# A change to a kernel

A Trainium2 kernel in raw Bass for eight cores. Each change is traced through the code before it is run; then its result is given, and at the end why.

## The inputs

From the reference program:

~~~python
kernel_name = 'mk_decoder_postln_d2_seqx_r4_b2a90a'
~~~

The reference program's inputs, by name, type and shape, before any split over the cores:

~~~text
x: float32 [4, 512, 256]
ctx_1024: float32 [4, 64, 256]
mask_Bx1xSxS2_bf0: bool [4, 1, 512, 64]
L0_attn_W_qkv: float32 [256, 768]
L0_attn_b_qkv: float32 [768]
L0_attn_W_out: float32 [256, 256]
L0_attn_b_out: float32 [256]
L0_xattn_Wq: float32 [256, 256]
L0_xattn_bq: float32 [256]
L0_xattn_Wk: float32 [256, 256]
L0_xattn_bk: float32 [256]
L0_xattn_Wv: float32 [256, 256]
L0_xattn_bv: float32 [256]
L0_xattn_Wo: float32 [256, 256]
L0_xattn_bo: float32 [256]
L0_ffn_routing_W: float32 [8, 256]
L0_ffn_expert_bias: float32 [8]
L0_ffn_sW1: float32 [256, 128]
L0_ffn_sb1: float32 [128]
L0_ffn_sW2: float32 [128, 256]
L0_ffn_sb2: float32 [256]
L0_ffn_rW1: float32 [8, 256, 128]
L0_ffn_rb1: float32 [8, 128]
L0_ffn_rW2: float32 [8, 128, 256]
L0_ffn_rb2: float32 [8, 256]
L1_attn_W: float32 [768, 256]
L1_attn_b: float32 [768]
L1_xattn_q_w: float32 [256, 256]
L1_xattn_q_b: float32 [256]
L1_xattn_k_w: float32 [256, 256]
L1_xattn_k_b: float32 [256]
L1_xattn_v_w: float32 [256, 256]
L1_xattn_v_b: float32 [256]
L1_xattn_o_w: float32 [256, 256]
L1_xattn_o_b: float32 [256]
L1_ffn_w_router: float32 [256, 8]
L1_ffn_w1: float32 [8, 256, 512]
L1_ffn_w3: float32 [8, 256, 512]
L1_ffn_w2: float32 [8, 512, 256]
L1_ffn_sw1: float32 [256, 512]
L1_ffn_sw3: float32 [256, 512]
L1_ffn_sw2: float32 [512, 256]
~~~

## The kernel

This version passes the check below. Parts that the changes do not touch are left out, as marked.

~~~python
from contextlib import ExitStack
import concourse.bass as bass
from concourse import mybir
F32 = mybir.dt.float32
F32R = mybir.dt.float32r
BF16 = mybir.dt.bfloat16
U8 = mybir.dt.uint8
U32 = mybir.dt.uint32
ALU = mybir.AluOpType
ACT = mybir.ActivationFunctionType
AX = mybir.AxisListType
P = 128
CORES = 8
B, S, D = 4, 512, 256
NT, KC = S // P, D // P
H, DH = 16, 16
SK = 64
NE = 8
HID1 = 512
HB1 = HID1 // P
EPS = 1e-5
# ... lines 22 to 24 left out
HALF = S // 2
HN = HALF // P
# ... lines 27 to 35 left out
SCALE_X = float(DH) ** -0.5
GONE = -3e38
CH = HB1 * (NE + 1)
NR, N13, N2, NM = 6, 4, 3, 3
GATES_AT = 6
AHEAD, BEHIND = 3, 3
# ... lines 42 to 81 left out
HALF_EVENTS = {
# ... lines 83 to 92 left out
    "dve_masked": {"x_sm": 2 * HN, "e_u": NE + 1},
    "dve_shifted": {"x_sub": 2 * HN, "e_ev": NE + 2},
# ... lines 95 to 97 left out
HALF_DMAS = "x_in xt_in".split()
SEMS = """w_c w_c2 w_bc w_aq w_akv w_rows w_rows2 w_o w_b w_d ctx_in pen_in f0_in pen cast setup a_pad a_one a_bias dve_own0 dve_own1 dve_owna
a_tq a_tkv a_qr a_kr a_q2 a_kt a_k2 a_vt a_v a_s a_mx a_nt a_qm a_st a_ex a_keep a_pv a_ot a_sa a_sp a_sat
c_tp c_ct c_k c_v c_kb0 c_kc c_kb1 c_vb
d_s d_mx d_ex d_vn d_out ln3_ag ln3_ep ln3_rs ln3_done dve_own
# ... lines 103 to 109 stand in the diff
            return ctx.enter_context(nc.sbuf_tensor(name, shape, dt))
        W = sb("W", [P, W_ALL])
        BR = sb("BR", [P, R_ALL])
        BC = sb("BC", [P, C_ALL])
        K = sb("K", [P, K_ALL])
        b2 = sb("b2", [NE, D])
# ... lines 116 to 118 left out
        fbuf = sb("fbuf", [P, NE + 1, 512])
# ... lines 120 to 125 left out
        raw2 = fbuf[:].rearrange("p a b -> p (a b)")[:, NR * 512:NR * 768].rearrange("p (n b) -> p n b", b=D)
        w13h, w13l = sb("w13h", [P, N13, 512], F32R), sb("w13l", [P, N13, 512], F32R)
        w2h, w2l = sb("w2h", [P, N2, D], F32R), sb("w2l", [P, N2, D], F32R)
        hmh, hml = sb("hmh", [P, NM, HALF], F32R), sb("hml", [P, NM, HALF], F32R)
        XTh, XTl = sb("XTh", [P, KC, HALF], F32R), sb("XTl", [P, KC, HALF], F32R)
        def both(name, shape, dt=F32):
            return [sb(f"{name}{h}", shape, dt) for h in range(2)]
        X, XT = both("X", [P, HN, D]), both("XT", [P, KC, HALF])
# ... lines 134 to 145 left out
        v_d = otok
# ... lines 147 to 154 left out
        ex = [r[:].rearrange("p (j s) -> p j s", j=HN) for r in r_d]
        hsF = r_c[1][:, 0:2 * HALF].rearrange("p (n s) -> p n s", n=2)
        hmF = r_c[1][:, 2 * HALF:5 * HALF].rearrange("p (n s) -> p n s", n=NM)
# ... lines 158 to 165 left out
        stats, mv = both("stats", [P, HN, 6]), both("mv", [P, HN, 2])
        veps, rstd = both("veps", [P, HN]), both("rstd", [P, HN])
# ... lines 168 to 171 left out
        cmb, cmbT = both("cmb", [P, HN, NE]), both("cmbT", [NE, HALF])
# ... lines 173 to 176 left out
        psum = ctx.enter_context(nc.psum_tensor("psum", [P, 8, 512], F32))
        bank = [psum[:, i, :] for i in range(8)]
# ... lines 179 to 194 left out
        f_w13 = [ctx.enter_context(nc.semaphore(f"f_w13_{i}")) for i in range(NR)]
        f_w2 = [ctx.enter_context(nc.semaphore(f"f_w2_{i}")) for i in range(NR)]
# ... lines 197 to 203 left out
            return BR[:, a:b]
        def col(name):
            a, b = CO[name]
            return BC[:, a:b]
        def const(name):
            a, b = KO[name]
            return K[:, a:b]
        ident = const("ident")
        class Own:
            def __init__(self, engine, sem):
                self.engine, self.sem, self.n = engine, sem, 0
            def mark(self, instruction):
                self.n += 1
                instruction.then_inc(self.sem, 1)
            def wait(self):
                self.engine.wait_ge(self.sem, self.n)
        with nc.Block() as block:
            @block.sync
            def _(sp):
                def load_first(c):
                    if c >= NR:
                        sp.wait_ge(s["f_13l"], c - NR + 1)
                    sp.dma_start(raw13[:, c % NR], experts[c, :, 0:512]).then_inc(f_w13[c % NR], 16)
                def load_second(c):
                    if c >= NR:
                        sp.wait_ge(s["f_2l"], c - NR + 1)
                    sp.dma_start(raw2[:, c % NR], experts[c, :, 512:768]).then_inc(f_w2[c % NR], 16)
                def load_weights(first, end, done):
                    a, b = WO[first][0], WO[end][0] if end else W_ALL
                    sp.dma_start(W[:, a:b], weights[:, a:b]).then_inc(s[done], 16)
                for h in range(2):
                    sp.dma_start(XT[h][:], xt[:, h * HALF:(h + 1) * HALF].rearrange("(k p) s -> p k s", p=P))\
                        .then_inc(group[h]["xt_in"], 16)
                    if h == 0:
                        load_weights("a_q", "a_kv", "w_aq")
                        sp.dma_start(BC[:, :], cols).then_inc(s["w_bc"], 16)
                        sp.dma_start(K[:, 0:K_FIRST], consts[:, 0:K_FIRST]).then_inc(s["w_c"], 16)
                        load_weights("a_kv", "x0_k", "w_akv")
                sp.dma_start(K[:, K_FIRST:], consts[:, K_FIRST:]).then_inc(s["w_c2"], 16)
                early = RO["x0_v"][1]
                for h in range(2):
                    sp.dma_start(X[h][:], x[h * HALF:(h + 1) * HALF].rearrange("(t p) d -> p t d", p=P))\
                        .then_inc(group[h]["x_in"], 16)
                    if h == 0:
                        sp.dma_start(BR[:, 0:early], rows[0:early].partition_broadcast(P)).then_inc(s["w_rows"], 16)
                        sp.dma_start(ctok[:, :], ctx_in).then_inc(s["ctx_in"], 16)
                        load_weights("x0_k", "a_o", "w_b")
                load_weights("a_o", "d_q", "w_o")
                sp.dma_start(mask8[:], mask.rearrange("(t p) k -> p t k", p=P)).then_inc(s["pen_in"], 16)
                sp.dma_start(BR[:, early:], rows[early:].partition_broadcast(P)).then_inc(s["w_rows2"], 16)
                sp.dma_start(fbuf[:], f0).then_inc(s["f0_in"], 16)
                sp.dma_start(b2[:, :], b2rows).then_inc(s["f0_in"], 16)
                load_weights("d_q", None, "w_d")
                for h in range(2):
                    sp.wait_ge(*at(h, "e_y", NE + 1))
                for c in range(CH + AHEAD + 1):
                    if c < CH:
# ... lines 261 to 269 stand in the diff
                def feature_major(dst, wt, m0, rhs):
                    for k in range(KC):
                        last = mm(dst, wt[:, k, m0:m0 + P], rhs[:, k, :], start=(k == 0), stop=(k == KC - 1))
                    return last
                def token_major(dst, src, t, wt):
                    for k in range(KC):
                        last = mm(dst, src[:, k, t * P:(t + 1) * P], wt[:, k, :], start=(k == 0), stop=(k == KC - 1))
# ... lines 277 to 347 left out
                def hide_later(group_, i):
# ... lines 349 to 352 left out
                    mm(bank[n % RING][:, P * g:P * (g + 1)], identb[:], causalb[:], start=False, stop=True,
                       skip_group_check=True).then_inc(s["a_s"], 1)
# ... lines 355 to 368 left out
                def turn_maxima(t):
                    pe.wait_ge(s["a_mx"], HPT * NJ * (t + 1))
                    if t == 0:
                        pe.wait_ge(s["a_qr"], NT)
                    elif t >= 2:
                        pe.wait_ge(s["a_sat"], t - 1)
                    tr(bank[3][:, 0:P], nm[t % 2][:], ident).then_inc(s["a_nt"], 1)
                def shifted(t, kb_, i, fill_first=False):
# ... lines 377 to 381 left out
                    elif m == 0:
                        pe.wait_ge(s["a_v"], NT)
# ... lines 384 to 424 left out
                def half(h):
                    m_, g = M[h], group[h]
                    def turn(src, done):
# ... lines 428 to 430 left out
                        last.then_inc(g[done], 1)
# ... lines 432 to 452 left out
                    else:
                        pe.wait_ge(s["a_ot"], NT)
# ... lines 455 to 458 left out
                    for blk in range(KC):
                        if blk:
                            yield
                        feature_major(m_[blk][:, 0:HALF], w("x0_q"), blk * P, XT[h]).then_inc(g["x_q"], 1)
# ... lines 463 to 465 left out
                    for u in range(2 * HN):
                        t, k = divmod(u, 2)
                        for i in range(4):
                            last = mm(m_[i][:, u * P:(u + 1) * P], qT[h][32 * i:32 * i + 32, k, t * P:(t + 1) * P],
                                      kb[0][32 * i:32 * i + 32, k, 2 * i:2 * i + 2, :], start=(u == 0), stop=True,
                                      skip_group_check=True)
# ... lines 472 to 514 left out
                    for e in range(NE + 2):
                        if e <= NE:
# ... lines 517 to 522 left out
                            feature_major(m_[e % 2][:, 0:HALF], fbuf[:, e, 0:D].rearrange("p (k n) -> p k n", k=KC),
                                          0, XT[h]).then_inc(g["e_h"], 1)
# ... lines 525 to 541 left out
                    pe.wait_ge(*at(h, "e_ev", NE))
# ... lines 543 to 548 left out
                    pe.wait_ge(*at(h, "e_ev", NE + 2))
# ... lines 550 to 602 left out
                def keep_warm(n, spare=bank[3]):
                    for _ in range(n):
                        mm(spare[:, :], identb[:], causalb[:].unsqueeze(1).to_broadcast([P, 4, P]), start=True, stop=True)
                for j in range(NT):
# ... lines 607 to 612 left out
                    for o in range(2):
                        for k in range(KC):
                            last = mm(bank[j][:, o * HALF:(o + 1) * HALF], kT[h][:, k, t * P:(t + 1) * P], qT[o][:, k, :],
                                      start=(k == 0), stop=(k == KC - 1))
                    last.then_inc(s["d_s"], 1)
                keep_warm(3, bank[5])
                for j in range(NT):
                    h, tk = divmod(j, HN)
                    pe.wait_ge(s["d_ex"], j + 1)
                    pe.wait_ge(s["d_vn"], j + 1)
# ... lines 623 to 629 stand in the diff
                    last = tr(bank[5][:, k * P:k * P + QW], X[0][0:QW, 0, k * P:(k + 1) * P], ident[0:QW, 0:QW])
                last.then_inc(s["xt4_ps"], 1)
                pe.wait_ge(s["xt4_a"], 1)
                for n, name in enumerate(("x1_q", "x1_qs")):
                    for blk in range(KC):
                        for k in range(KC):
                            last = mm(bank[6][:, (2 * n + blk) * QW:(2 * n + blk + 1) * QW],
                                      w(name)[:, k, blk * P:(blk + 1) * P], XT[0][:, k, 0:QW],
                                      start=(k == 0), stop=(k == KC - 1))
                last.then_inc(s["w_q"], 1)
                mm(bank[7][:, :], identb[:], windowb[:].unsqueeze(1).to_broadcast([P, 8, SK]), start=True, stop=False)
# ... lines 641 to 645 left out
                keep_warm(12)
                pe.wait_ge(s["w_ex"], 1)
                for pr in range(4):
                    last = tr(bank[5][:, pr * P:(pr + 1) * P], pb[0][:, 0, pr * P:(pr + 1) * P], ident)
                last.then_inc(s["w_tp"], 1)
                pe.wait_ge(s["w_pt"], 1)
                for k in range(KC):
                    for pr in range(4):
                        to = (4 * k + pr) * 2 * (DH + 1)
# ... lines 655 to 661 stand in the diff
                last.then_inc(s["w_op"], 1)
                pe.wait_ge(s["w_oa"], 1)
                for k in range(KC):
                    last = mm(bank[5][0:QW, 0:D], OT[0][:, k, 0:QW], w("x1_o")[:, k, :], start=(k == 0), stop=(k == KC - 1))
# ... lines 666 to 689 stand in the diff
                    (lh, ll), (rh, rl) = lhs, rhs
                    mm(dst, lh, rh, start=start, stop=False, skip_group_check=True)
                    mm(dst, ll, rh, start=False, stop=False, skip_group_check=True)
                    return mm(dst, lh, rl, start=False, stop=stop, skip_group_check=True)
                for k in range(CH + BEHIND):
                    if k < CH:
                        pe.wait_ge(s["f_13l"], k + 1)
                        if k >= 4:
                            pe.wait_ge(s["f_m"], k - 3)
                        if k == 0:
                            last = first_chunk()
                        for n in range(2 if k else 0):
                            for kc in range(KC):
                                w_at = slice((2 * n + kc) * P, (2 * n + kc + 1) * P)
                                last = split(FH[k % 4][:, n * HALF:(n + 1) * HALF],
                                             (w13h[:, k % N13, w_at], w13l[:, k % N13, w_at]),
# ... lines 706 to 713 stand in the diff
                                          start=(kc == 0), stop=(kc == KC - 1))
                        last.then_inc(s["q_lg"], 1)
# ... lines 716 to 732 stand in the diff
                def key_side(t):
                    act.wait_ge(s["a_kt"], t + 1)
                    A(K2[t], KT[t], ACT.Identity, bias=const("kones"), scale=const("krows")).then_inc(s["a_k2"], 1)
                def value_side(t):
                    act.wait_ge(s["a_vt"], t + 1)
                    act.wait_ge(s["a_one"], NT)
                    A(V2[t][:, :, :, 0:DH].rearrange("p g i e -> p (g i) e"),
                      bank[4 + t][:, :].rearrange("p (n e) -> p n e", e=2 * DH)[:, :, DH:2 * DH], ACT.Copy)\
# ... lines 741 to 749 left out
                def turned_sums(t):
                    act.wait_ge(s["a_sp"], t + 1)
                    src = bank[5 if t == NT - 1 else 3][:, P:(KC + 1) * P].rearrange("p (k s) -> p k s", k=KC)
                    A(XT[t // HN][:, :, (t % HN) * P:(t % HN + 1) * P], src, ACT.Copy).then_inc(s["a_sat"], 1)
                def half(h):
                    m_, g = M[h], group[h]
                    def turned(dst, ps, done):
                        act.wait_ge(*at(h, ps))
                        A(dst[:, 0, :], m_[2][:, 0:HALF], ACT.Copy).then_inc(g[done], 1)
# ... lines 759 to 769 left out
                    for blk in range(KC):
# ... lines 771 to 773 left out
                        A(qT[h][:, blk, :], m_[blk][:, 0:HALF], ACT.Identity, bias=col("x0_q")[:, blk:blk + 1],
                          scale=SCALE_X).then_inc(g["x_qt"], 1)
                    for u in range(2 * HN + 1):
# ... lines 777 to 783 left out
                        if u >= 1:
# ... lines 785 to 789 left out
                            A(ptb[h][:, b_ % 2, :], m_[b_ % 2][:, :], ACT.Copy).then_inc(g["x_pt"], 1)
# ... lines 791 to 794 left out
                    for e in range(NE + 1):
# ... lines 796 to 802 left out
                        if e == 0:
                            yield
                            act.wait_ge(*at(h, "g_a"))
                            A(ga[h][:, 1], ga[h][:, 0], ACT.Exp).then_inc(g["g_e"], 1)
                            yield
                            act.wait_ge(*at(h, "g_b1"))
                            A(ga[h][:, 4], ga[h][:, 2], ACT.Ln).then_inc(g["g_l"], 1)
                    yield
                    turned(XT[h], "xt3_ps", "xt3_a")
                    for blk in range(KC):
                        yield
                        act.wait_ge(*at(h, "d_qk", KC))
                        A(qT[h][:, blk, :], m_[0][:, blk * HALF:(blk + 1) * HALF], ACT.Identity,
                          bias=col("d_q")[:, blk:blk + 1], scale=1.0 / D).then_inc(g["d_q"], 1)
# ... lines 817 to 832 left out
                def split_first(c):
                    act.wait_ge(f_w13[c % NR], 16 * (c // NR + 1))
                    if c >= N13:
                        act.wait_ge(s["f_h"], c - N13 + 1)
                    A(w13h[:, c % N13], raw13[:, c % NR], ACT.Copy).then_inc(s["f_13h"], 1)
                def split_second(c):
                    act.wait_ge(f_w2[c % NR], 16 * (c // NR + 1))
                    if c >= N2:
                        act.wait_ge(s["f_y"], c - N2 + 1)
                    A(w2h[:, c % N2], raw2[:, c % NR], ACT.Copy).then_inc(s["f_2h"], 1)
                for c in range(AHEAD):
                    split_first(c)
                for j in range(NT):
                    h, t = divmod(j, HN)
                    act.wait_ge(s["d_mx"], j + 1)
                    A(ex[h][:, t, :], bank[j][:, :], ACT.Exp, bias=nmax[0][:, j:j + 1],
                      accum_out=rsum[0][:, j:j + 1]).then_inc(s["d_ex"], 1)
                act.wait_ge(s["xt4_ps"], 1)
                A(XT[0][:, :, 0:QW], bank[5][:, 0:KC * P].rearrange("p (k q) -> p k q", k=KC)[:, :, 0:QW], ACT.Copy)\
                    .then_inc(s["xt4_a"], 1)
                act.wait_ge(s["w_sub"], 1)
# ... lines 854 to 871 stand in the diff
                        if c >= NM:
                            act.wait_ge(s["f_y"], c - NM + 1)
                        A(hmh[:, c % NM, :], hmF[:, c % NM, :], ACT.Copy).then_inc(s["f_hh"], 1)
                    if k == GATES_AT:
                        act.wait_ge(s["q_a"], 1)
# ... lines 877 to 884 stand in the diff
                nought = pool.to_reg(0.0)
                def query_side(t):
                    pool.wait_ge(s["a_qr"], t + 1)
                    pool.tensor_tensor(Q2[t], QR[t % 2], qside[:], ALU.add).then_inc(s["a_q2"], 1)
                def keys_and_values(t):
                    pool.wait_ge(s["a_kr"], t + 1)
                    pool.tensor_tensor(KT[t].rearrange("p (r c) -> p r c", c=H), KR[t % 2].rearrange("p (r c) -> p r c", c=H),
                                       col("a_kv").unsqueeze(1).to_broadcast([P, HT, H]), ALU.add).then_inc(s["a_kt"], 1)
# ... lines 893 to 898 left out
                def half(h):
                    g = group[h]
                    def rsqrt(st):
                        pool.wait_ge(*at(h, f"ln{st}_ag"))
                        pool.tensor_scalar(veps[h][:], mv[h][:, :, 1], EPS, None, ALU.add).then_inc(g[f"ln{st}_ep"], 1)
                        pool.wait_ge(*at(h, f"ln{st}_ep"))
                        pool.tensor_tensor(rstd[h][:], veps[h][:], expo[:, 0:HN], ALU.pow).then_inc(g[f"ln{st}_rs"], 1)
                    def add_bias(st, name):
                        if st:
                            pool.wait_ge(*at(h, f"xt{st}_ps"))
                        else:
                            pool.wait_ge(group[h]["x_in"], 16)
                        pool.wait_ge(s["w_rows2" if st else "w_rows"], 16)
                        pool.tensor_tensor(X[h][:], X[h][:], row(name).unsqueeze(1).to_broadcast([P, HN, D]), ALU.add)\
                            .then_inc(g[f"x_bias{st}"], 1)
# ... lines 914 to 920 left out
                    rsqrt(0)
# ... lines 922 to 924 left out
                    rsqrt(1)
                    yield
                    add_bias(2, "f0_o")
                    yield
                    pool.wait_ge(*at(h, "g_c"))
                    pool.tensor_tensor(ga[h][:, 6], ga[h][:, 5], expo[:, 4:5].unsqueeze(1).to_broadcast([P, HN, NE]),
# ... lines 931 to 941 stand in the diff
                pool.wait_ge(s["w_c"], 16)
                pool.tensor_tensor(qside[:].rearrange("p (g r c) -> p g r c", g=NJ, c=H),
                                   col("a_q").unsqueeze(1).unsqueeze(1).to_broadcast([P, NJ, TR, H]),
                                   const("qside").unsqueeze(2).unsqueeze(3).to_broadcast([P, NJ, TR, H]), ALU.add)\
                    .then_inc(s["a_bias"], 1)
                pool.wait_ge(s["a_bias"], 1)
                for t in range(NT):
# ... lines 949 to 953 left out
                interleave("pool", half)
                def rest_of_first(c):
                    pool.wait_ge(s["f_13h"], c + 1)
                    pool.tensor_tensor(w13l[:, c % N13], raw13[:, c % NR], w13h[:, c % N13].bitcast(F32), ALU.subtract)\
# ... lines 958 to 964 stand in the diff
                    .then_inc(s["x1_bias"], 1)
                def rest_of_second(c):
# ... lines 967 to 979 stand in the diff
                def statistics(h, own):
                    own.wait()
                    for t in range(HN):
                        own.mark(V.bn_stats(stats[h][:, t, :], X[h][:, t, :]))
                    own.wait()
                    for t in range(HN):
                        last = V.bn_aggr(mv[h][:, t, :], stats[h][:, t, :])
                    return last
                def normalise(h, t):
                    return V.tensor_scalar(X[h][:, t, :], X[h][:, t, :], mv[h][:, t, 0:1], rstd[h][:, t:t + 1],
                                           ALU.subtract, ALU.mult)
                def pick(h, own):
# ... lines 992 to 994 left out
                    own.wait()
# ... lines 996 to 998 left out
                    own.wait()
                    own.mark(V.tensor_copy(ixf[h][:], ix[h][:]))
                    yield
                    own.wait()
# ... lines 1003 to 1006 left out
                    own.wait()
                def context():
# ... lines 1009 to 1011 left out
                    V.tensor_scalar(pen[:], mask8[:], GONE, 10.0, ALU.mult, ALU.mult).then_inc(s["pen"], 1)
# ... lines 1013 to 1018 left out
                    for blk in range(KC):
                        V.scalar_tensor_tensor(kr[:, 0, blk], kbank(1, blk), col("x1_k")[:, blk:blk + 1], rk[:, 0:SK],
                                               ALU.add, ALU.mult).then_inc(s["c_kc"], 1)
                        V.scalar_tensor_tensor(kr[:, 1, blk], kbank(2, blk), col("x1_ks")[:, blk:blk + 1],
                                               rk[:, SK:2 * SK], ALU.add, ALU.mult).then_inc(s["c_kc"], 1)
# ... lines 1024 to 1029 left out
                    V.tensor_tensor(kr[:, 2], kr[:, 0], kr[:, 1], ALU.add).then_inc(s["c_kc"], 1)
                    v.wait_ge(s["c_kc"], 5)
                    for blk in range(KC):
                        yield
                        V.tensor_tensor(kb[1][:, blk], kr[:, 2, blk].unsqueeze(1).to_broadcast([P, 8, SK]), blkmask,
                                        ALU.mult).then_inc(s["c_kb1"], 1)
# ... lines 1036 to 1045 left out
                def prepare():
                    v.wait_ge(s["w_bc"], 16)
                    V.tensor_scalar_mul(col("x0_q"), col("x0_q"), SCALE_X).then_inc(s["cast"], 1)
                    V.tensor_scalar_mul(col("d_q"), col("d_q"), 1.0 / D).then_inc(s["cast"], 1)
# ... lines 1050 to 1085 left out
                def attended_out(t):
# ... lines 1087 to 1089 left out
                    attn_own.wait()
                    V.tensor_tensor(SA[t % 2][:].rearrange("p (c e) -> p c e", e=DH), OTM[t % 2][:, :, 0:DH],
                                    over.to_broadcast([P, H, DH]), ALU.mult).then_inc(s["a_sa"], 1)
                attn_own = Own(v, s["dve_owna"])
                def half(h):
                    m_, g = M[h], group[h]
                    own = Own(v, s[f"dve_own{h}"])
                    def turned(dst, ps, done):
                        v.wait_ge(*at(h, ps))
                        V.tensor_copy(dst[:, 1, :], m_[3][:, 0:HALF]).then_inc(g[done], 1)
                    def add_result(done, bias):
                        v.wait_ge(*at(h, done))
                        v.wait_ge(*at(h, bias))
                        own.mark(V.tensor_tensor(X[h][:], m_[0][:, :].rearrange("p (t d) -> p t d", t=HN), X[h][:], ALU.add))
                    def norm_in(st):
                        statistics(h, own).then_inc(g[f"ln{st}_ag"], 1)
                    def norm_out(st):
                        v.wait_ge(*at(h, f"ln{st}_rs"))
                        for t in range(HN):
                            last = normalise(h, t)
                        last.then_inc(g[f"ln{st}_done"], 1)
# ... lines 1111 to 1135 left out
                    for u in range(2 * HN):
# ... lines 1137 to 1139 left out
                        V.tensor_tensor(sc[h][:, u].rearrange("p (i a) k -> p i a k", a=2),
                                        psum[:, 4 * h:4 * h + 4, u * P:(u + 1) * P].rearrange("p i (a k) -> p i a k", a=2),
                                        pen[:, HN * h + u // 2, :].unsqueeze(1).unsqueeze(1).to_broadcast([P, 4, 2, SK]),
                                        ALU.add).then_inc(g["x_sm"], 1)
                    for u in range(2 * HN):
# ... lines 1145 to 1149 left out
                        own.wait()
                        V.tensor_tensor(sc[h][:, u], sc[h][:, u], mx.unsqueeze(2).to_broadcast([P, 8, SK]), ALU.subtract)\
                            .then_inc(g["x_sub"], 1)
                    for t in range(HN):
# ... lines 1154 to 1158 left out
                        own.wait()
                        V.tensor_tensor(otok[h][:, t, :].rearrange("p (h e) -> p h e", e=DH), sums[:, :, 0:DH],
                                        over.to_broadcast([P, H, DH]), ALU.mult).then_inc(g["x_on"], 1)
# ... lines 1162 to 1173 left out
                    V.tensor_tensor(lg[h][:], m_[0][:, 0:HN * NE].rearrange("p (t e) -> p t e", e=NE),
                                    row("f0_r").unsqueeze(1).to_broadcast([P, HN, NE]), ALU.add).then_inc(g["g_ls"], 1)
                    v.wait_ge(*at(h, "g_ls"))
                    V.scalar_tensor_tensor(ga[h][:, 0], lg[h][:], -1.0, lg[h][:], ALU.mult, ALU.min).then_inc(g["g_a"], 1)
                    for _ in pick(h, own):
                        pass
                    def gate():
# ... lines 1181 to 1183 left out
                        V.tensor_scalar(G[:, 2], G[:, 1], 1.0, None, ALU.add).then_inc(g["g_b1"], 1)
                        v.wait_ge(*at(h, "g_b1"))
                        own.mark(V.tensor_scalar(G[:, 3], G[:, 2], -1.0, None, ALU.add))
                        own.wait()
                        own.mark(V.tensor_scalar(G[:, 5], G[:, 3], 0.0, None, ALU.is_equal))
                        own.mark(V.tensor_scalar(G[:, 6], G[:, 3], 1e-30, None, ALU.max))
                        own.wait()
                        own.mark(V.reciprocal(G[:, 3], G[:, 6]))
                        own.mark(V.tensor_tensor(G[:, 7], G[:, 5], G[:, 1], ALU.mult))
                        own.wait()
                        own.mark(V.tensor_tensor(G[:, 5], G[:, 3], G[:, 1], ALU.mult))
                        own.wait()
# ... lines 1196 to 1198 left out
                        own.wait()
                        own.mark(V.tensor_tensor(G[:, 6], G[:, 3], G[:, 7], ALU.add))
                        own.wait()
                        V.scalar_tensor_tensor(G[:, 5], lg[h][:], 0.0, G[:, 6], ALU.max, ALU.add).then_inc(g["g_c"], 1)
                        own.mark(V.tensor_tensor(G[:, 3], oh[h][:, 0], oh[h][:, 1], ALU.add))
                        own.wait()
                    def gate_end():
                        yield
                        v.wait_ge(*at(h, "g_p"))
                        V.tensor_tensor(cmb[h][:], ga[h][:, 6], ga[h][:, 3], ALU.mult).then_inc(g["g_cmb"], 1)
                        v.wait_ge(*at(h, "g_cmb"))
                        own.mark(V.tensor_scalar(ga[h][:, 7], cmb[h][:], 0.5, None, ALU.mult))
                        own.wait()
# ... lines 1212 to 1224 left out
                    for e in range(NE + 2):
                        if e <= NE:
                            yield
                            v.wait_ge(*at(h, "e_s", e + 1))
                            V.scalar_tensor_tensor(hx[h][:, e % 2, :], ht[h][:, e % 2, :], 1.0, hx[h][:, e % 2, :],
                                                   ALU.add, ALU.mult).then_inc(g["e_u"], 1)
# ... lines 1231 to 1240 left out
                    V.tensor_copy(cmbT[h][:], m_[1][0:NE, 0:HALF]).then_inc(g["e_ct"], 1)
                    yield
                    leave(NE + 1)
                    v.wait_ge(*at(h, "e_ev", NE + 2))
# ... lines 1245 to 1249 left out
                    for blk in range(KC):
                        yield
                        v.wait_ge(*at(h, "d_qk", 2 * KC))
                        V.tensor_scalar(kT[h][:, blk, :], m_[1][:, blk * HALF:(blk + 1) * HALF], col("d_k")[:, blk:blk + 1],
                                        None, ALU.add).then_inc(g["d_k"], 1)
                    yield
                    v.wait_ge(*at(h, "d_v"))
                    V.tensor_tensor(v_d[h][:], m_[2][:, :].rearrange("p (t d) -> p t d", t=HN),
                                    row("d_v").unsqueeze(1).to_broadcast([P, HN, D]), ALU.add).then_inc(g["d_va"], 1)
# ... lines 1259 to 1265 left out
                for t in range(2):
                    turn_queries(t)
                    turn_keys(t)
                    if t == 0:
                        v.wait_ge(s["w_c"], 16)
                        V.tensor_copy(identb[:], ident).then_inc(s["cast"], 1)
# ... lines 1272 to 1299 left out
                def over_sum(j):
                    h, t = divmod(j, HN)
                    v.wait_ge(s["d_ex"], j + 1)
                    own.mark(V.reciprocal(rinv[0][:, j:j + 1], rsum[0][:, j:j + 1]))
                    v.wait_ge(*at(h, "d_va"))
                    own.wait()
                    V.tensor_scalar(v_d[h][:, t, :], v_d[h][:, t, :], rinv[0][:, j:j + 1], None, ALU.mult)\
                        .then_inc(s["d_vn"], 1)
                for j in range(NT + 2):
                    if j < NT:
                        v.wait_ge(s["d_s"], j + 1)
# ... lines 1311 to 1325 stand in the diff
                    for blk in range(KC):
                        own.mark(V.scalar_tensor_tensor(qwa[:, n, blk, :], bank[6][:, (2 * n + blk) * QW:(2 * n + blk + 1) * QW],
                                                        col(name)[:, blk:blk + 1], rq[:, n * QW:(n + 1) * QW],
                                                        ALU.add, ALU.mult))
                own.wait()
# ... lines 1331 to 1342 stand in the diff
                own.mark(V.reciprocal(over, sums[:, :, DH:DH + 1]))
# ... lines 1344 to 1363 stand in the diff
                    V.tensor_copy(lg[0][:], bank[7][:, 0:HN * NE].rearrange("p (t e) -> p t e", e=NE)).then_inc(s["q_ls"], 1)
                    yield
                    v.wait_ge(s["q_ls"], 1)
                    yield from pick(0, own)
                    V.tensor_tensor(G[:, 0, :, 0:1], top[0][:, :, 1:2], top[0][:, :, 0:1], ALU.subtract).then_inc(s["q_a"], 1)
                    yield
                    v.wait_ge(s["q_e"], 1)
                    own.mark(V.tensor_scalar(G[:, 2, :, 0:1], G[:, 1, :, 0:1], 1.0, None, ALU.add))
                    own.wait()
                    own.mark(V.reciprocal(G[:, 3, :, 0:1], G[:, 2, :, 0:1]))
                    own.wait()
# ... lines 1375 to 1377 left out
                    own.wait()
                    own.mark(V.tensor_tensor(G[:, 6], oh[0][:, 1], G[:, 4, :, 0:1].to_broadcast([P, HN, NE]), ALU.mult))
                    own.wait()
                    yield
                    own.mark(V.tensor_tensor(G[:, 7], G[:, 5], G[:, 6], ALU.add))
                    own.wait()
                    V.tensor_scalar(cmb[0][:], G[:, 7], 0.5, None, ALU.mult).then_inc(s["q_cmb"], 1)
                    v.wait_ge(s["q_cmb"], 1)
                def evacuate(e):
                    y = bank[6 + e % 2]
                    v.wait_ge(s["f_y"], HB1 * (e + 1))
                    if e >= 1:
                        v.wait_ge(s["f_ev"], e)
                    if e == 0:
                        last = V.scalar_tensor_tensor(X[0][:], y[:, :].rearrange("p (t d) -> p t d", t=HN), 0.5,
                                                      X[0][:], ALU.mult, ALU.add)
                    else:
                        for t in range(HN):
                            last = V.scalar_tensor_tensor(X[0][:, t, :], y[:, t * D:(t + 1) * D],
                                                          cmb[0][:, t, e - 1:e], X[0][:, t, :], ALU.mult, ALU.add)
                    last.then_inc(s["f_ev"], 1)
                def rest_of_hidden(c):
                    v.wait_ge(s["f_hh"], c + 1)
                    V.tensor_tensor(hml[:, c % NM, :], hmF[:, c % NM, :], hmh[:, c % NM, :].bitcast(F32), ALU.subtract)\
                        .then_inc(s["f_hl"], 1)
                gate = gates()
                for k in range(CH):
                    h13 = bank[2 + k % 4]
                    v.wait_ge(s["f_s"], k + 1)
                    own.mark(V.scalar_tensor_tensor(hsF[:, k % 2, :], hsF[:, k % 2, :], 1.0, h13[:, 0:HALF],
                                                    ALU.add, ALU.mult))
                    if k >= 1:
                        rest_of_hidden(k - 1)
                    own.wait()
                    if k >= NM:
                        v.wait_ge(s["f_hh"], k - NM + 1)
                        v.wait_ge(s["f_hl"], k - NM + 1)
                    V.tensor_tensor(hmF[:, k % NM, :], h13[:, HALF:S], hsF[:, k % 2, :], ALU.mult).then_inc(s["f_m"], 1)
# ... lines 1416 to 1425 stand in the diff
    g = {k: np.asarray(v) for k, v in inputs.items()}
    def chunks(a):
        return np.ascontiguousarray(a.reshape(-1, P, a.shape[1]).transpose(1, 0, 2)).reshape(P, -1)
    e = np.arange(DH)
    third = [(np.arange(H)[:, None] * 3 * DH + n * DH + e[None, :]).ravel() for n in range(3)]
    f = np.arange(D)
# ... lines 1432 to 1470 left out
    own = [list(range(c * reach // 2, (c + 1) * reach // 2)) +
           list(range(reach + c * (blocks - reach) // 2, reach + (c + 1) * (blocks - reach) // 2)) for c in range(2)]
# ... lines 1473 to 1498 left out
    for core in range(CORES):
# ... lines 1500 to 1510 left out
    for core in range(CORES):
# ... lines 1512 to 1514 left out
~~~

## The check

Each version is built for the chip and then run in the instruction-level simulator with its race detector on. The run must end, and the outputs must be finite and agree with the reference within bounds. A version can fail by a data race, a semaphore race, a deadlock, NaN or inf, wrong values, a read of memory that it has not written, or a refusal by the build. The simulator fills memory that was never written with NaN and refuses most reads of bytes that still belong to an earlier tile. The race detector takes semaphore waits and drains, with what follows from them, as order. Queue order serves between TensorE's matmuls and transposes, except in the row-tile case below; on another engine it does not order a compute instruction's write after an earlier compute instruction's read, whatever the distance. It also counts as data races, when nothing orders them, two engines on one PSUM bank and 32-partition quadrant, reads included; two matmuls from different row tiles of one tiling mode into one bank and quadrant; and two Pool instructions in which different Q7 cores both read or both write the same 16 partitions, the cores being counted from each operand's start partition. A wait on an engine's compute instruction covers its earlier compute instructions. Most reads of SBUF or PSUM bytes last written under another tensor's name are refused, padding included.

## Change 1, to the kernel above

~~~diff
--- before.py
+++ after.py
@@ -103,7 +103,7 @@
 xt4_ps xt4_a x1_bias w_q w_qt w_s w_sub w_ex w_tp w_pt w_pv w_on w_op w_oa w_out
 ln4_ag ln4_ep ln4_rs ln4_done
 q_tp q_ta q_tv q_lg q_ls q_a q_e q_cmb
-q_xh q_xl q_xh1 q_xl1 f_13h f_13l f_2h f_2l f_h f_s f_m f_hh f_hl f_y f_ev ln5_ag ln5_ep ln5_rs f_ln f_out""".split()
+q_xh q_xl q_xh1 q_xl1 f_13h f_13l f_2h f_2l f_h f_s f_m f_hh f_hl f_y f_ev ln5_ag ln5_ep ln5_rs f_last f_ln f_out""".split()
 def decoder(nc, x, ctx_in, mask, weights, rows, cols, consts, b2rows, xt, f0, experts, out):
     with ExitStack() as ctx:
         def sb(name, shape, dt=F32):
@@ -261,9 +261,10 @@
                         load_first(c)
                     if c > AHEAD:
                         load_second(c - AHEAD - 1)
-                sp.wait_ge(s["f_ln"], HN)
-                sp.dma_start(out.rearrange("(t p) d -> p t d", p=P), X[0][:]).then_inc(s["f_out"], 16)
-                sp.wait_ge(s["f_out"], 16)
+                for t in range(HN):
+                    sp.wait_ge(s["f_ln"], t + 1)
+                    sp.dma_start(out[t * P:(t + 1) * P, :], X[0][:, t, :]).then_inc(s["f_out"], 16)
+                sp.wait_ge(s["f_out"], 16 * HN)
             @block.tensor
             def _(pe):
                 mm, tr = nc.tensor.matmul, nc.tensor.transpose
@@ -623,7 +624,8 @@
                     for t in range(HN):
                         last = mm(bank[4][:, t * D:(t + 1) * D], ex[h][:, tk, t * P:(t + 1) * P], v_d[h][:, tk, :],
                                   start=(j == 0 and t == 0), stop=(j == NT - 1), skip_group_check=True)
-                last.then_inc(s["d_out"], 1)
+                        if j == NT - 1:
+                            last.then_inc(s["d_out"], 1)
                 keep_warm(16)
                 pe.wait_ge(s["ln3_done"], 1)
                 for k in range(KC):
@@ -655,7 +657,13 @@
                         last = mm(bank[6][0:QW, to:to + 2 * (DH + 1)], ptb[0][:, 0, pr * P + k * QW:pr * P + (k + 1) * QW],
                                   vb[1][:, 4 * k + pr, :, :], start=True, stop=True)
                 last.then_inc(s["w_pv"], 1)
-                keep_warm(4)
+                def turn_tokens(t, n):
+                    pe.wait_ge(s["ln4_done"], n)
+                    for k in range(KC):
+                        last = tr(bank[k][:, t * P:(t + 1) * P], X[0][:, t, k * P:(k + 1) * P], ident)
+                    last.then_inc(s["q_tp"], 1)
+                turn_tokens(1, 1)
+                keep_warm(2)
                 pe.wait_ge(s["w_on"], 1)
                 for k in range(KC):
                     last = tr(bank[7][:, k * P:k * P + QW], otw[0:QW, k * P:(k + 1) * P], ident[0:QW, 0:QW])
@@ -666,24 +674,20 @@
                 last.then_inc(s["w_out"], 1)
                 keep_warm(14)
                 FH, FY = bank[2:6], bank[6:8]
-                for t in range(HN):
-                    pe.wait_ge(s["ln4_done"], t + 1)
-                    for k in range(KC):
-                        last = tr(bank[k][:, t * P:(t + 1) * P], X[0][:, t, k * P:(k + 1) * P], ident)
-                last.then_inc(s["q_tp"], 1)
+                turn_tokens(0, 2)
                 def first_chunk():
                     for n in range(2):
                         dst = FH[0][:, n * HALF:(n + 1) * HALF]
                         for kc in range(KC):
                             w_at = slice((2 * n + kc) * P, (2 * n + kc + 1) * P)
                             if n == 0:
-                                pe.wait_ge(s["q_xh" if kc == 0 else "q_xh1"], 1)
+                                pe.wait_ge(s["q_xh" if kc == 0 else "q_xh1"], HN)
                             mm(dst, w13h[:, 0, w_at], XTh[:, kc, :], start=(kc == 0), stop=False, skip_group_check=True)
                             mm(dst, w13l[:, 0, w_at], XTh[:, kc, :], start=False, stop=False, skip_group_check=True)
                         for kc in (1, 0):
                             w_at = slice((2 * n + kc) * P, (2 * n + kc + 1) * P)
                             if n == 0:
-                                pe.wait_ge(s["q_xl1" if kc else "q_xl"], 1)
+                                pe.wait_ge(s["q_xl1" if kc else "q_xl"], HN)
                             last = mm(dst, w13h[:, 0, w_at], XTl[:, kc, :], start=False, stop=(kc == 0), skip_group_check=True)
                     return last
                 def split(dst, lhs, rhs, start, stop):
@@ -706,8 +710,8 @@
                                              (XTh[:, kc, :], XTl[:, kc, :]), kc == 0, kc == KC - 1)
                         last.then_inc(s["f_h"], 1)
                     if k == 0:
-                        pe.wait_ge(s["q_ta"], 1)
-                        pe.wait_ge(s["q_tv"], 1)
+                        pe.wait_ge(s["q_ta"], HN)
+                        pe.wait_ge(s["q_tv"], HN)
                         for t in range(HN):
                             for kc in range(KC):
                                 last = mm(FY[1][:, t * NE:(t + 1) * NE], XT[0][:, kc, t * P:(t + 1) * P], w("f1_r")[:, kc, :],
@@ -716,17 +720,26 @@
                     if k >= BEHIND:
                         c = k - BEHIND
                         e, hb = divmod(c, HB1)
-                        pe.wait_ge(s["f_hl"], c + 1)
-                        pe.wait_ge(s["f_2l"], c + 1)
+                        if c < CH - 1:
+                            pe.wait_ge(s["f_hl"], c + 1)
+                            pe.wait_ge(s["f_2l"], c + 1)
+                        else:
+                            pe.wait_ge(f_w2[c % NR], 16 * (c // NR + 1))
+                            pe.wait_ge(s["f_m"], c + 1)
                         if hb == 0 and e == 1:
                             pe.wait_ge(s["q_ls"], 1)
                         if hb == 0 and e >= 2:
                             pe.wait_ge(s["f_ev"], e - 1)
                         for t in range(HN):
                             toks = slice(t * P, (t + 1) * P)
-                            last = split(FY[e % 2][:, t * D:(t + 1) * D], (hmh[:, c % NM, toks], hml[:, c % NM, toks]),
-                                         (w2h[:, c % N2], w2l[:, c % N2]), hb == 0 and t == 0, hb == HB1 - 1)
-                        last.then_inc(s["f_y"], 1)
+                            if c == CH - 1:
+                                mm(FY[e % 2][:, t * D:(t + 1) * D], hmF[:, c % NM, toks], raw2[:, c % NR], start=False,
+                                   stop=True, skip_group_check=True).then_inc(s["f_last"], 1)
+                            else:
+                                last = split(FY[e % 2][:, t * D:(t + 1) * D], (hmh[:, c % NM, toks], hml[:, c % NM, toks]),
+                                             (w2h[:, c % N2], w2l[:, c % N2]), hb == 0 and t == 0, hb == HB1 - 1)
+                        if c < CH - 1:
+                            last.then_inc(s["f_y"], 1)
             @block.scalar
             def _(act):
                 A = nc.scalar.activation
@@ -854,18 +867,23 @@
                 A(pb[0][:, 0, :], sc[0][:, 0, :, :].rearrange("p a b -> p (a b)"), ACT.Exp).then_inc(s["w_ex"], 1)
                 act.wait_ge(s["w_tp"], 1)
                 A(ptb[0][:, 0, :], bank[5][:, :], ACT.Copy).then_inc(s["w_pt"], 1)
+                def turned_tokens(t, n):
+                    toks = slice(t * P, (t + 1) * P)
+                    act.wait_ge(s["q_tp"], n)
+                    A(XTh[:, 0, toks], bank[0][:, toks], ACT.Copy).then_inc(s["q_xh"], 1)
+                    A(XT[0][:, 0, toks], bank[0][:, toks], ACT.Copy).then_inc(s["q_ta"], 1)
+                turned_tokens(1, 1)
                 act.wait_ge(s["w_op"], 1)
                 A(OT[0][:, :, 0:QW], bank[7][:, 0:KC * P].rearrange("p (k q) -> p k q", k=KC)[:, :, 0:QW], ACT.Copy)\
                     .then_inc(s["w_oa"], 1)
-                act.wait_ge(s["q_tp"], 1)
-                A(XTh[:, 0, :], bank[0][:, 0:HALF], ACT.Copy).then_inc(s["q_xh"], 1)
-                A(XT[0][:, 0, :], bank[0][:, 0:HALF], ACT.Copy).then_inc(s["q_ta"], 1)
-                for k in range(CH + 1):
-                    if k < CH:
-                        act.wait_ge(s["f_h"], k + 1)
-                        if k >= 2:
-                            act.wait_ge(s["f_m"], k - 1)
-                        A(hsF[:, k % 2, :], bank[2 + k % 4][:, 0:HALF], ACT.Tanh, scale=0.5).then_inc(s["f_s"], 1)
+                turned_tokens(0, 2)
+                for k in range(CH):
+                    if k >= CH - AHEAD:
+                        split_second(k - 1)
+                    act.wait_ge(s["f_h"], k + 1)
+                    if k >= 2:
+                        act.wait_ge(s["f_m"], k - 1)
+                    A(hsF[:, k % 2, :], bank[2 + k % 4][:, 0:HALF], ACT.Tanh, scale=0.5).then_inc(s["f_s"], 1)
                     if k >= 1:
                         c = k - 1
                         act.wait_ge(s["f_m"], c + 1)
@@ -877,8 +895,8 @@
                         A(ga[0][:, 1, :, 0:1], ga[0][:, 0, :, 0:1], ACT.Exp).then_inc(s["q_e"], 1)
                     if k < CH - AHEAD:
                         split_first(k + AHEAD)
-                    if k >= 1:
-                        split_second(k - 1)
+                        if k >= 1:
+                            split_second(k - 1)
             @block.gpsimd
             def _(pool):
                 expo = const("expo")
@@ -931,11 +949,12 @@
                                        ALU.pow).then_inc(g["g_p"], 1)
                     yield
                     rsqrt(2)
-                def rsqrt(st):
-                    pool.wait_ge(s[f"ln{st}_ag"], HN)
-                    pool.tensor_scalar(veps[0][:], mv[0][:, :, 1], EPS, None, ALU.add).then_inc(s[f"ln{st}_ep"], 1)
-                    pool.wait_ge(s[f"ln{st}_ep"], 1)
-                    pool.tensor_tensor(rstd[0][:], veps[0][:], expo[:, 0:HN], ALU.pow).then_inc(s[f"ln{st}_rs"], 1)
+                def rsqrt(st, t, n):
+                    pool.wait_ge(s[f"ln{st}_ag"], n)
+                    pool.tensor_scalar(veps[0][:, t:t + 1], mv[0][:, t, 1:2], EPS, None, ALU.add).then_inc(s[f"ln{st}_ep"], 1)
+                    pool.wait_ge(s[f"ln{st}_ep"], n)
+                    pool.tensor_tensor(rstd[0][:, t:t + 1], veps[0][:, t:t + 1], expo[:, 0:1], ALU.pow)\
+                        .then_inc(s[f"ln{st}_rs"], 1)
                 for t in range(NT):
                     pool.memset(V2[t], 1.0).then_inc(s["a_one"], 1)
                 pool.wait_ge(s["w_bc"], 16)
@@ -958,7 +977,8 @@
                         .then_inc(s["f_13l"], 1)
                 for c in range(AHEAD):
                     rest_of_first(c)
-                rsqrt(3)
+                rsqrt(3, 0, 1)
+                rsqrt(3, 1, 2)
                 pool.wait_ge(s["xt4_ps"], 1)
                 pool.wait_ge(s["ln3_done"], HN)
                 pool.tensor_tensor(X[0][:], X[0][:], row("x1_o").unsqueeze(1).to_broadcast([P, HN, D]), ALU.add)\
@@ -967,13 +987,15 @@
                     pool.wait_ge(s["f_2h"], c + 1)
                     pool.tensor_tensor(w2l[:, c % N2], raw2[:, c % NR], w2h[:, c % N2].bitcast(F32), ALU.subtract)\
                         .then_inc(s["f_2l"], 1)
-                rsqrt(4)
-                for c in range(AHEAD, CH + AHEAD + 1):
+                rsqrt(4, 1, 1)
+                rsqrt(4, 0, 2)
+                for c in range(AHEAD, CH + AHEAD):
                     if c < CH:
                         rest_of_first(c)
                     if c > AHEAD:
                         rest_of_second(c - AHEAD - 1)
-                rsqrt(5)
+                rsqrt(5, 0, 1)
+                rsqrt(5, 1, 2)
             @block.vector
             def _(v):
                 V = nc.vector
@@ -1311,15 +1333,19 @@
                         V.tensor_reduce(nmax[0][:, j:j + 1], bank[j][:, :], AX.X, ALU.max, negate=True).then_inc(s["d_mx"], 1)
                     if j >= 2:
                         over_sum(j - 2)
-                v.wait_ge(s["d_out"], 1)
+                def tile_statistics(st, t):
+                    own.wait()
+                    own.mark(V.bn_stats(stats[0][:, t, :], X[0][:, t, :]))
+                    own.wait()
+                    V.bn_aggr(mv[0][:, t, :], stats[0][:, t, :]).then_inc(s[f"ln{st}_ag"], 1)
                 v.wait_ge(*at(0, "xt3_ps"))
-                own.mark(V.tensor_tensor(X[0][:], bank[4][:, :].rearrange("p (t d) -> p t d", t=HN), X[0][:], ALU.add))
-                def layernorm(st, done):
-                    statistics(0, own).then_inc(s[f"ln{st}_ag"], HN)
-                    v.wait_ge(s[f"ln{st}_rs"], 1)
-                    for t in range(HN):
-                        normalise(0, t).then_inc(s[done], 1)
-                layernorm(3, "ln3_done")
+                for t in range(HN):
+                    v.wait_ge(s["d_out"], t + 1)
+                    own.mark(V.tensor_tensor(X[0][:, t, :], bank[4][:, t * D:(t + 1) * D], X[0][:, t, :], ALU.add))
+                    tile_statistics(3, t)
+                for t in range(HN):
+                    v.wait_ge(s["ln3_rs"], t + 1)
+                    normalise(0, t).then_inc(s["ln3_done"], 1)
                 v.wait_ge(s["w_q"], 1)
                 rq = const("ropeq")
                 for n, name in enumerate(("x1_q", "x1_qs")):
@@ -1331,12 +1357,16 @@
                 for blk in range(KC):
                     V.tensor_tensor(qw[:, blk, blk * QW:(blk + 1) * QW], qwa[:, 0, blk, :], qwa[:, 1, blk, :], ALU.add)\
                         .then_inc(s["w_qt"], 1)
+                v.wait_ge(s["x1_bias"], 1)
+                tile_statistics(4, 1)
                 cur = sc[0][:, 0]
                 v.wait_ge(s["w_s"], 1)
                 scored = bank[7][:, :].rearrange("p (h k) -> p h k", k=SK)
                 own.mark(V.tensor_reduce(wmax[:], scored, AX.X, ALU.max))
                 own.wait()
                 V.tensor_tensor(cur, scored, wmax[:].unsqueeze(2).to_broadcast([P, 8, SK]), ALU.subtract).then_inc(s["w_sub"], 1)
+                v.wait_ge(s["ln4_rs"], 1)
+                normalise(0, 1).then_inc(s["ln4_done"], 1)
                 v.wait_ge(s["w_pv"], 1)
                 sums = bank[6][0:QW, 0:H * (DH + 1)].rearrange("p (h e) -> p h e", e=DH + 1)
                 over = rinv[0][0:QW, 0:H].unsqueeze(2)
@@ -1344,20 +1374,25 @@
                 own.wait()
                 V.tensor_tensor(otw[0:QW, :].rearrange("p (h e) -> p h e", e=DH), sums[:, :, 0:DH],
                                 over.to_broadcast([QW, H, DH]), ALU.mult).then_inc(s["w_on"], 1)
+                def turned_tokens(t, n):
+                    toks = slice(t * P, (t + 1) * P)
+                    v.wait_ge(s["q_tp"], n)
+                    V.tensor_copy(XTh[:, 1, toks], bank[1][:, toks]).then_inc(s["q_xh1"], 1)
+                    v.wait_ge(s["q_xh1"], n)
+                    V.tensor_tensor(XTl[:, 1, toks], bank[1][:, toks], XTh[:, 1, toks].bitcast(F32), ALU.subtract)\
+                        .then_inc(s["q_xl1"], 1)
+                    v.wait_ge(s["q_xh"], n)
+                    v.wait_ge(s["q_ta"], n)
+                    V.tensor_tensor(XTl[:, 0, toks], bank[0][:, toks], XTh[:, 0, toks].bitcast(F32), ALU.subtract)\
+                        .then_inc(s["q_xl"], 1)
+                    V.tensor_copy(XT[0][:, 1, toks], bank[1][:, toks]).then_inc(s["q_tv"], 1)
+                turned_tokens(1, 1)
                 v.wait_ge(s["w_out"], 1)
-                v.wait_ge(s["x1_bias"], 1)
                 own.mark(V.tensor_tensor(X[0][0:QW, 0, :], bank[5][0:QW, 0:D], X[0][0:QW, 0, :], ALU.add))
-                layernorm(4, "ln4_done")
-                v.wait_ge(s["q_tp"], 1)
-                V.tensor_copy(XTh[:, 1, :], bank[1][:, 0:HALF]).then_inc(s["q_xh1"], 1)
-                v.wait_ge(s["q_xh1"], 1)
-                V.tensor_tensor(XTl[:, 1, :], bank[1][:, 0:HALF], XTh[:, 1, :].bitcast(F32), ALU.subtract)\
-                    .then_inc(s["q_xl1"], 1)
-                v.wait_ge(s["q_xh"], 1)
-                v.wait_ge(s["q_ta"], 1)
-                V.tensor_tensor(XTl[:, 0, :], bank[0][:, 0:HALF], XTh[:, 0, :].bitcast(F32), ALU.subtract)\
-                    .then_inc(s["q_xl"], 1)
-                V.tensor_copy(XT[0][:, 1, :], bank[1][:, 0:HALF]).then_inc(s["q_tv"], 1)
+                tile_statistics(4, 0)
+                v.wait_ge(s["ln4_rs"], 2)
+                normalise(0, 0).then_inc(s["ln4_done"], 1)
+                turned_tokens(0, 2)
                 def gates():
                     G = ga[0]
                     v.wait_ge(s["q_lg"], 1)
@@ -1416,10 +1451,15 @@
                     next(gate, None)
                     if k >= HB1 + BEHIND and (k - BEHIND) % HB1 == 0:
                         evacuate((k - BEHIND) // HB1 - 1)
-                rest_of_hidden(CH - 1)
-                evacuate(NE)
-                v.wait_ge(s["f_ev"], NE + 1)
-                layernorm(5, "f_ln")
+                v.wait_ge(s["f_ev"], NE)
+                for t in range(HN):
+                    v.wait_ge(s["f_last"], t + 1)
+                    own.mark(V.scalar_tensor_tensor(X[0][:, t, :], bank[6 + NE % 2][:, t * D:(t + 1) * D],
+                                                    cmb[0][:, t, NE - 1:NE], X[0][:, t, :], ALU.mult, ALU.add))
+                    tile_statistics(5, t)
+                for t in range(HN):
+                    v.wait_ge(s["ln5_rs"], t + 1)
+                    normalise(0, t).then_inc(s["f_ln"], 1)
 def kernel(**inputs):
     import numpy as np
     from concourse.bass_utils import run_bass_kernel_spmd
~~~

### Trace

1. Inventory, in diff order.
 - SEMS gains `f_last`.
 - SP: the output goes as two DMAs from `X[0][:, t, :]`, waits `f_ln` t+1, final `f_out` 32.
 - PE: `d_out` is raised per token tile in bank 4.
 - PE: `turn_tokens(1, 1)` moves ahead of `w_on`, and `turn_tokens(0, 2)` stays late; banks 0 and 1, `q_tp` 1 then 2; `keep_warm` 4 becomes 2.
 - PE: `q_xh`, `q_xh1`, `q_xl`, `q_xl1`, `q_ta`, `q_tv` are waited at HN = 2.
 - PE: the last chunk c = 35 uses `hmF` and `raw2` directly, raising `f_last` per tile.
 - ACT: `turned_tokens`, the loop cut to `range(CH)`, `split_second` moved for k >= 33.
 - Pool: `rsqrt(st, t, n)` by column; `rest_of_second` ends at 34.
 - DVE: `tile_statistics`, LN3, LN4 and LN5 by tile, `turned_tokens`, and an inline last evacuation.

2. Output DMAs. `normalise(0, t).then_inc(s["f_ln"], 1)` raises 1 for t=0 and 2 for t=1. SP waits 1 then 2, and each DMA reads its own tile. Two DMAs share `f_out`, but the only wait is for 32, the full total, so no partial count can satisfy it. Closed.

3. `d_out`. Final trip j = 3: PE issues `mm(bank[4][:, 0:256], ...)` for t=0 with `d_out` -> 1, then `mm(bank[4][:, 256:512], ...)` for t=1 with `d_out` -> 2. No wait stands between them. DVE runs `v.wait_ge(s["d_out"], t + 1)`: at t=0 it waits for 1 and then reads `bank[4][:, 0:256]` on all 128 partitions. Question: is the t=1 matmul ordered against this read? The value 1 is raised by the t=0 matmul, and covers only that one and the earlier ones. The other DVE wait in front, `xt3_ps`, belongs to an earlier transposition. The t=1 matmul follows its increment and waits for nothing from DVE. Columns are disjoint, but both accesses are in bank 4, in all four quadrants. The Trainium skill's PSUM page says that a different address in the same bank and quadrant still collides, and that the guard must be by bank and quadrant. Before the change the single increment came after t=1, so the read was ordered. This suspicion does not close: it is an unordered TensorE write and VectorE read on one bank.

4. The last chunk, on the same pattern. c = 35, e = 8, hb = 3: `FY[0]` is bank 6. The t=0 matmul raises `f_last` to 1 and the t=1 matmul writes `bank[6][:, 256:512]` with no wait. DVE waits `f_last` >= 1 and `f_ev` >= 8, then reads `bank[6 + NE % 2][:, 0:256]`, bank 6. Nothing orders it with the t=1 matmul. A second conflict of the same kind.

5. Data for chunk 35. Slot 35 % 6 = 5 receives loads 5, 11, 17, 23, 29, 35: six loads, 96. PE waits `16 * (35 // 6 + 1)` = 96. `hmF` slot 2 is covered by `f_m` >= 36. Both operands are F32, and `start=False` adds to the chunk 32-34 sums. Operands are present and complete.

6. Is there a deadlock in the shortened loops? ACT calls `split_second(k-1)` for k = 1..32, giving 0..31, then at the head of k = 33, 34, 35, giving 32, 33, 34. The waits on `f_y` are 30, 31, 32, which PE raises in trips 32, 33, 34. Trip 34 needs `f_hl` and `f_2l` at 32, from hidden chunk 31 (ACT k=32, DVE k=32) and `split_second(31)` (ACT k=32), and `f_m` 31. All lie before ACT k=35. `rest_of_second` reaches c = 34, where `range(AHEAD, CH + AHEAD)` ends at 38 and 38 - 4 = 34. `f_y` totals 35; DVE's greatest wait on it, in `evacuate(7)`, is 32. No cycle.

7. `turn_tokens`. PE writes columns 128:256 of banks 0 and 1, `q_tp` = 1. ACT reads bank 0 twice; DVE reads bank 1, then waits `q_xh` and `q_ta` at 1 before bank 0. Could PE's second visit overlap these? It waits `ln4_done` >= 2, raised by DVE after `turned_tokens(1, 1)`, whose waits include ACT's reads. The second round repeats at count 2. These banks stay exclusive, in contrast with banks 4 and 6.

8. LN4 order. Pool adds `x1_o`, `x1_bias` = 1; DVE takes tile 1's statistics, `ln4_ag` = 1; Pool's `rsqrt(4, 1, 1)` raises `ln4_rs` to 1; DVE normalises tile 1, `ln4_done` = 1; PE turns it, having already issued `w_pv`. Then tile 0 gets the attention result, `ln4_ag` = 2, `ln4_rs` = 2. Neither chain waits on a later step. Reuse of `rstd` after LN3 is covered by Pool's wait on `ln3_done` >= 2; `mv` is rewritten by DVE after `ln3_rs` >= 2, which covers Pool's reads, and after `x1_bias` >= 1, which Pool raises behind `ln3_done` >= 2 and which covers DVE's own reads.

9. LN3 and LN5 `rsqrt`: `veps` and `rstd` columns are [P, 1], with `ln_ep` waits 1 and 2. `bn_aggr` follows `own.wait()`, and the statistics follow the marked write of `X[0]`. No new hazard.

10. Weighing. Counts, loads and the tile split of the norms hold. Two places release a DVE read of a PSUM bank while the same bank's second matmul is still unguarded: bank 4 at `d_out` and bank 6 at `f_last`. Both are unordered on every schedule, and bank 4 comes first. The forecast is a data race as a PSUM bank conflict, first at DVE's addition from `bank[4]` for t=0.

Verdict before the run: it fails with a data race (chance of passing: 4 in 100).

### Result

The version failed with a data race.

~~~text
PsumBankConflict: PSUM bank conflict (core 0): DVE READ(psum) and the earlier PE WRITE(psum) both use PSUM bank 4, partitions 0-31, and nothing orders them: the earlier instruction is PE instruction #643 and engine DVE is only synchronized with PE instructions through #642.
Prior Instruction I-1224 :  PE Matmult out=[dt.float32@psum_set+2304:[[4096, 128], [1, 256]]] in=[dt.float32@r_a1_set+256:[[2048, 128], [1, 256]], dt.float32@r_d1_set+640:[[1024, 128], [1, 128]]] start_tensor_calc=False stop_tensor_calc=True tile_size=(128, 128) tile_position=(0, 0)  update:S[d_out]++1
Current Instruction I-3797 : DVE TensorTensor out=[dt.float32@X0_set:[[512, 128], [1, 256]]] in=[dt.float32@psum_set+2048:[[4096, 128], [1, 256]], dt.float32@X0_set:[[512, 128], [1, 256]]] op=AluOpType.add  update:S[dve_own]++1
~~~

## Trying a fix

Steps 3 and 4 found this. PE #642 is the t=0 matmul behind `d_out` 1, and #643 is t=1, writing offset 2304 in bank 4 beside DVE's read at 2048. The first DVE read needs both matmuls counted; `f_last` on bank 6 likewise.

~~~diff
--- before.py
+++ after.py
@@ -1341,5 +1341,5 @@
                 v.wait_ge(*at(0, "xt3_ps"))
                 for t in range(HN):
-                    v.wait_ge(s["d_out"], t + 1)
+                    v.wait_ge(s["d_out"], HN)
                     own.mark(V.tensor_tensor(X[0][:, t, :], bank[4][:, t * D:(t + 1) * D], X[0][:, t, :], ALU.add))
                     tile_statistics(3, t)
@@ -1454,5 +1454,5 @@
                 v.wait_ge(s["f_ev"], NE)
                 for t in range(HN):
-                    v.wait_ge(s["f_last"], t + 1)
+                    v.wait_ge(s["f_last"], HN)
                     own.mark(V.scalar_tensor_tensor(X[0][:, t, :], bank[6 + NE % 2][:, t * D:(t + 1) * D],
                                                     cmb[0][:, t, NE - 1:NE], X[0][:, t, :], ALU.mult, ALU.add))
~~~

Each semaphore reaches HN = 2 with the t=1 matmul, so DVE reads bank 4 or 6 only after PE has finished there. PE needs nothing from those reads to issue its second matmul, so no cycle arises. The per-tile statistics, norms and output DMAs stay. The remaining risk is a fault hidden later, in the early turn of tile 1 or the unsplit last chunk; the counts recounted there close. Chance of passing: 88 in 100.

The patched version passed the check.

The run confirms that with both waits at HN nothing else fails the check; the patched version was not run on a chip. The patch cures the fault, since both tiles' matmuls into the bank now come before DVE's first read of it. The `f_last` hunk was not tested alone. It gives up the overlap of tile 0's addition with PE's second matmul, so the per-tile increments release nothing earlier. A separate bank for tile 1 would allow that overlap, if one is free at each place.

## Why change 1 failed

The deciding rule is the one that the Trainium skill's PSUM page gives: guard by bank and quadrant, not by address. Before the change the one increment followed both tiles' matmuls, and the final expert's `f_y` likewise, so DVE read neither bank early.

A chip would be exposed too: the page measured a TensorE write against a VectorE read of one bank and quadrant, disjoint columns included, as `PSUM_COLLISION` on every execute in which the two streams were made to overlap. Whether the two accesses overlap in time in this kernel on a chip was not measured.

The trace in hindsight. The forecast was right. Step 3 decided it, and the message names its exact pair. Step 4 found the same form in bank 6 at `f_last`. The first run stopped earlier, so that one was never reported, and the patched version mends both waits together. Recounted: 96 for `f_w2[5]`, 35 for `f_y`, `f_y` waits of 30, 31 and 32, and second chunks ending at 34 all hold. Step 8's order of `w_pv` before `turn_tokens(1, 1)` stands in the diff. The patched version keeps the tile-wise norms, the `turn_tokens` order and the shortened loops, so its pass settles the doubts of steps 6 to 9 for the simulator only.

To carry over. When one increment after several matmuls into a PSUM bank is split into one per matmul, check whether a later matmul still writes that bank and quadrant while the reader released by the first increment runs, even if the columns are disjoint.
